# A change to a kernel

A Trainium2 kernel in raw Bass. Each change is traced through the code before it is run; then its result is given, and at the end why.

## The inputs

From the reference program:

~~~python
kernel_name = 'mk_perceiver_d1_seqx_r2_0f4abe'
~~~

The reference program's inputs, by name, type and shape:

~~~text
x: float32 [16, 64, 512]
ctx_1024: float32 [16, 512, 512]
L0_xattn_Wq: float32 [512, 512]
L0_xattn_bq: float32 [512]
L0_xattn_Wk: float32 [512, 512]
L0_xattn_bk: float32 [512]
L0_xattn_Wv: float32 [512, 512]
L0_xattn_bv: float32 [512]
L0_attn_x_proj_w: float32 [1024, 512]
L0_attn_dt_proj_w: float32 [1024, 512]
L0_attn_dt_proj_b: float32 [1024]
L0_attn_A_log: float32 [1024, 16]
L0_attn_D: float32 [1024]
L0_attn_B_proj_w: float32 [16, 512]
L0_attn_C_proj_w: float32 [16, 512]
L0_attn_conv_w: float32 [1024, 1, 4]
L0_attn_conv_b: float32 [1024]
L0_attn_out_proj_w: float32 [512, 1024]
L0_ffn_gate_weight: float32 [16, 512]
L0_ffn_e_bias: float32 [16]
L0_ffn_gate_proj: float32 [16, 256, 512]
L0_ffn_up_proj: float32 [16, 256, 512]
L0_ffn_down_proj: float32 [16, 512, 256]
~~~

## The kernel

This version passes the check below. Parts that the changes do not touch are left out, as marked.

~~~python
from contextlib import ExitStack
import concourse.bass as bass
from concourse import mybir
ALU = mybir.AluOpType
ACT = mybir.ActivationFunctionType
F32 = mybir.dt.float32
F32R = mybir.dt.float32r
AX_X = mybir.AxisListType.X
P = 128
D = 512
DC = D // P
T = 64
NB = 16
S_CTX = 512
KEYS = S_CTX // 2
KC = KEYS // P
G = 4
GB = NB // G
GT = GB * T
NT = GT // P
NU = 2 * GB
TI = T // 2
H = 8
DH = D // H
Q = H * TI
QB = Q // P
DI = 1024
NBK = DI // P
NS = 16
SW = NBK * GT
TAPS = 4
E = 16
TOPK = 4
I = 256
IC = I // P
NG = 4
PIECES = 2
RAW = 5
CA = G - 1
JA = E * CA
JOBS = JA + E
SCAN_FROM = 4
SCAN_JOBS = 39
OUT_JOB = SCAN_FROM + SCAN_JOBS + 1
BK_PER_NORM = 512 // (NT * P)
EPS = 1e-5
RESET = 1e30
C_BQ = 0
C_BV = C_BQ + DC
C_DTB = C_BV + DC
C_CW = C_DTB + NBK
C_CB = C_CW + NBK * TAPS
C_D = C_CB + NBK
C_A = C_D + NBK
C_BK = C_A + NBK * NS
C_EB = C_BK + DC * H
C_T4 = C_EB + E
C_T16 = C_T4 + NG * NG
C_ID = C_T16 + E * E
C_END = C_ID + P
def job(j):
    return (j // CA, j // CA, j % CA) if j < JA else (E + j - JA, j - JA, G - 1)
def first_job(c):
    return c if c < CA else JA
def x_item(j):
    return j + 2 * min(j + 1, CA) + (2 if j >= JA else 0)
def y_item(j):
    return j + (1 if j >= OUT_JOB else 0)
def last_job(k):
    return CA * (k + 1) - 1 if k < E else JA + k - E
def splits(j):
    out = []
    for k in range(1, 2 * E):
        f = CA * k if k < E else JA + k - E
        at = (max(f - 4, -1), f - 3) if k <= E else (f - 2, f - 2)
        out += [(k, p) for p in range(PIECES) if at[p] == j]
    return out
SCAN_PARTS = 4
STATS_UNIT = 3
def scan_parts(j):
    return [(q // SCAN_PARTS, q % SCAN_PARTS) for q in range(SCAN_PARTS, NS * SCAN_PARTS)
            if SCAN_FROM + (q - SCAN_PARTS) * SCAN_JOBS // ((NS - 1) * SCAN_PARTS) == j]
def perceiver_block(nc, x, ctx_t, ctx_n, wq_t, wk, wv_t, xp_t, dt_t, bc_t, ow_t, gate_t,
                    eg_t, eu_t, ed_t, params, bc_dram, out):
    with ExitStack() as es:
        def sb(name, cols, dtype=F32, stack=es):
            return stack.enter_context(nc.sbuf_tensor(name, [P, cols], dtype))
        def sem(name):
            return es.enter_context(nc.semaphore(name))
        xs_ = sb("x_tokens", G * NT * D)
        xs = xs_[:, :].rearrange("p (n d) -> p n d", d=D)
        nrm_ = sb("normed", 2 * NT * D)
        nrm = nrm_[:, :].rearrange("p (n d) -> p n d", d=D)
        sb8 = nrm_[0:H, 0:NU * Q].rearrange("p (u h i) -> p u h i", u=NU, h=H)
        bcT = nrm_[0:2 * NS, 0:GT]
        comb_ = sb("comb", G * NT * E)
        xT_ = sb("normed_t", DC * GT)
        xT = xT_[:, :].rearrange("p (c t) -> p c t", c=DC)
        ow_ = sb("out_w", NBK * D)
        ow = ow_[:, :].rearrange("p (k d) -> p k d", k=NBK)
        dA_ = sb("decay", 2 * SW)
        dA = [dA_[:, s * SW:(s + 1) * SW] for s in range(2)]
        hs_ = sb("state", SW)
        acc_ = sb("y_acc", SW)
        acc = acc_[:, :].rearrange("p (k t) -> p k t", k=NBK)
        del_1 = sb("delta_odd", SW)
        u_1 = sb("u_odd", SW)
        bcs_ = sb("bc_bcast", 4 * GT)
        bcs = [bcs_[:, s * 2 * GT:(s + 1) * 2 * GT].rearrange("p (w t) -> p w t", w=2) for s in range(2)]
        par = sb("params", C_END)
        gwt_ = sb("gate_weights", DC * E)
        gwt = gwt_[:, :].rearrange("p (c n) -> p c n", c=DC)
        ident = par[:, C_ID:C_ID + P]
        lgs = [sb(f"route_logits_{c}", NT * E)[:, :] for c in range(G)]
        sc, sfc, gs = (sb(f"route_{n}", NT * E)[:, :] for n in ("score", "choice", "group"))
        st_ = sb("stats", 6 * G * NT)
        mv_ = sb("mean_var", 2 * NT)
        rstd = sb("rstd", NT)
        mv1_ = sb("mean_var_x", 2 * G * NT)
        rstd1 = sb("rstd_x", G * NT)
        nmax = sb("neg_max", 2 * QB)
        rsum = sb("row_sum", 2 * QB)
        ones8 = sb("ones", 1)
        epsc = sb("eps", 1)
        with ExitStack() as early:
            ctx_ = sb("ctx", 2 * (DC * KEYS + KC * D), stack=early)
            ctxT = [ctx_[:, s * 2048:s * 2048 + 1024].rearrange("p (c k) -> p c k", c=DC) for s in range(2)]
            ctxN = [ctx_[:, s * 2048 + 1024:s * 2048 + 2048].rearrange("p (j d) -> p j d", j=KC) for s in range(2)]
            w_ = sb("attn_weights", 3 * DC * D, stack=early)
            wq, wkt, wv = (w_[:, k * 2048:(k + 1) * 2048].rearrange("p (c d) -> p c d", c=DC) for k in range(3))
            pp_ = sb("probs", 4 * QB * KEYS, stack=early)
            prob = [pp_[:, s * 512:(s + 1) * 512].rearrange("p (b k) -> p b k", b=QB) for s in range(2)]
            probT = [pp_[:, 1024 + s * 512:1536 + s * 512].rearrange("p (j q) -> p j q", j=KC) for s in range(2)]
            qT_ = sb("q_t", DC * GT, stack=early)
            qT = qT_[:, :].rearrange("p (m t) -> p m t", m=DC)
            del_0 = sb("delta_even", SW, stack=early)
            u_0 = sb("u_even", SW, stack=early)
            XP = GB * (T + TAPS - 1)
            xi_ = sb("conv_in", 2 * 2 * XP, stack=early)
            xi = [xi_[:, s * 2 * XP:(s + 1) * 2 * XP].rearrange("p (k t) -> p k t", t=T + TAPS - 1) for s in range(2)]
            bcw_ = sb("bc_weights", DC * 2 * NS, stack=early)
            bcw = bcw_[:, :].rearrange("p (c n) -> p c n", c=DC)
            QT_ = sb("queries_ctx", NU * DC * Q, stack=early)
            QT = QT_[:, :].rearrange("p (u c q) -> p u c q", u=NU, c=DC)
            dtw = QT_[:, 0:4096].rearrange("p (c n) -> p c n", c=DC)
            xp = QT_[:, 4096:8192].rearrange("p (c n) -> p c n", c=DC)
            sp_tmp = QT_[:, 0:SW]
            th_tmp = QT_[:, SW:2 * SW]
        del_s = [del_0[:, :], del_1[:, :]]
        u_s = [u_0[:, :], u_1[:, :]]
        dlt, u = ([a.rearrange("p (k t) -> p k t", k=NBK) for a in v] for v in (del_s, u_s))
        raw = [sb(f"raw_w{q}", 1024)[:, :] for q in range(3)]
        def gate_up_slot(s):
            return [[sb(f"w_{n}{p}_{s}", 1024, F32R)[:, :].rearrange("p (c i) -> p c i", c=DC) for p in range(PIECES)]
                    for n in ("hi", "lo")]
        def input_slot(s):
            return [sb(f"x_{n}_{s}", DC * GT, F32R)[:, :] for n in ("hi", "lo")]
        def down_slot(s):
            return sb(f"w_down_{s}", IC * D)[:, :].rearrange("p (i d) -> p i d", i=IC)
        w_gu = [gate_up_slot(0)]
        xm = [input_slot(0), input_slot(1)]
        hid = [sb(f"hidden_{s}", IC * GT)[:, :] for s in range(2)]
        w_dn = [down_slot(0)]
        w_gu.append(gate_up_slot(1))
        xm.append(input_slot(2))
        w_dn.append(down_slot(1))
        raw += [sb(f"raw_w{q}", 1024)[:, :] for q in range(3, RAW)]
        rank_ = sb("rank_scratch", 2 * NT * E * E)
        rk1, rk2 = (rank_[:, k * NT * E * E:(k + 1) * NT * E * E] for k in range(2))
        bank = [es.enter_context(nc.psum_tensor(f"bank{i}", [P, 512], F32)) for i in range(8)]
        X = [(bank[0], bank[1]), (bank[2], bank[3])]
        Y = [(bank[4], bank[5]), (bank[6], bank[7])]
        par_in = sem("params_in")
        x_in = sem("x_in")
        xr_in = sem("x_rest_in")
        sw_in = sem("small_w_in")
        wq_in = sem("wq_in")
        wk_in = sem("wk_in")
        wv_in = sem("wv_in")
        ctxT_in = [sem(f"ctx_t_in{s}") for s in range(2)]
        ctxN_in = [sem(f"ctx_n_in{s}") for s in range(2)]
        dtw_in = sem("dt_w_in")
        xpw_in = sem("xp_w_in")
        ow_in = sem("out_w_in")
        raw_in = [sem(f"raw_w_in{q}") for q in range(RAW)]
        down_in = [sem(f"down_w_in{s}") for s in range(2)]
        bc_in = [sem(f"bc_in{s}") for s in range(2)]
        bc_out = sem("bc_written")
        out_done = sem("out_done")
        act_step = sem("act_step")
        dve_step = sem("dve_step")
        aexp = sem("a_exp")
        ones_rdy = sem("constants_ready")
        pad_rdy = sem("conv_pads_ready")
        var_rdy = sem("var_ready")
        std_rdy = sem("std_ready")
        nrm_rdy = sem("norm_ready")
        a_full = sem("bankA_full")
        a_free = sem("bankA_free")
        d_full = sem("bankD_full")
        d_free = sem("bankD_free")
        sb8_rdy = sem("qbk_ready")
        q_full = sem("ctx_queries_full")
        q_free = sem("ctx_queries_copied")
        s_full = sem("scores_full")
        nm_rdy = sem("neg_max_ready")
        p_exp = sem("probs_exp")
        sum_rdy = sem("sum_inverted")
        p_nrm = sem("probs_normed")
        t_full = sem("probsT_full")
        t_copied = sem("probsT_copied")
        x1_rdy = sem("attn_added")
        bc_rdy = sem("bc_ready")
        conv_done = sem("conv_done")
        sp_rdy = sem("softplus_ready")
        tanh_rdy = sem("tanh_ready")
        dl_rdy = sem("delta_ready")
        ys_rdy = sem("y_started")
        da_rdy = sem("decay_ready")
        scan_rd = sem("decay_read")
        step_done = sem("scan_step_done")
        w_hi_rdy = sem("w_hi_ready")
        w_rdy = sem("w_split")
        xt_rdy = sem("experts_x_t_ready")
        xm_rdy = sem("experts_x_split")
        lg_rdy = sem("logits_ready")
        x_full = sem("x_pair_full")
        x_free = sem("x_pair_free")
        th_rdy = sem("tanh_gate_ready")
        h_rdy = sem("hidden_ready")
        y_full = sem("y_pair_full")
        y_free = sem("y_pair_free")
        out_rdy = sem("out_ready")
        SOFT = 2
        TAIL = 2
        LEAD = 4
        NORM_A = DC // BK_PER_NORM
        QPAIRS = DC * DC // 2
        ATTN_A = DC + 2 * NU + DC
        PROJ_A = 1 + NBK
        GROUP_A = 2 * NORM_A + ATTN_A + PROJ_A
        CONV_JOBS = [NORM_A + ATTN_A + NORM_A + 1 + NBK // 2 + g * GROUP_A for g in range(G)]
        class Count:
            n = 0
        def ctx_read(n):
            return NORM_A + n // NU * GROUP_A + DC + 2 * (n % NU + 1)
        block = es.enter_context(nc.Block())
        @block.sync
        def _(sp):
            def load_ctx_t(n):
                if n < G * NU:
                    if n >= 2:
                        sp.wait_ge(s_full, n - 1)
                    sp.dma_start(ctxT[n % 2], ctx_t[n // 2, n % 2].rearrange("(c p) k -> p c k", p=P))\
                      .then_inc(ctxT_in[n % 2], 16)
            def load_ctx_n(n):
                if n < G * NU:
                    if n >= 2:
                        sp.wait_ge(a_full, ctx_read(n - 2))
                    rows = ctx_n[n // 2].rearrange("(j p two) d -> two p j d", p=P, two=2)
                    sp.dma_start(ctxN[n % 2], rows[n % 2]).then_inc(ctxN_in[n % 2], 16)
            def load_proj(g):
                sp.wait_ge(x1_rdy, g + 1)
                sp.dma_start(dtw, dt_t.rearrange("(c p) n -> p c n", p=P)).then_inc(dtw_in, 16)
                sp.dma_start(xp, xp_t.rearrange("(c p) n -> p c n", p=P)).then_inc(xpw_in, 16)
            def store_bc(g):
                sp.wait_ge(bc_rdy, g + 1)
                sp.dma_start(bc_dram[g], bcT).then_inc(bc_out, 16)
                sp.wait_ge(bc_out, 16 * (g + 1))
            def load_bc(k):
                if k >= 2:
                    sp.wait_ge(step_done, k - 1)
                src = bc_dram[k // NS].rearrange("(w s) t -> s w t", w=2)[k % NS]
                sp.dma_start(bcs[k % 2], src.unsqueeze(0).to_broadcast([P, 2, GT])).then_inc(bc_in[k % 2], 16)
            def load_raw(q):
                if q < 2 * E * PIECES:
                    if q >= RAW:
                        sp.wait_ge(w_rdy, q - RAW + 1)
                    elif q == 0:
                        sp.wait_ge(x1_rdy, G)
                    elif q == 3:
                        sp.wait_ge(ys_rdy, G)
                    w = (eg_t, eu_t)[q % 2][q // 2 % E]
                    sp.dma_start(raw[q % RAW].rearrange("p (c i) -> p c i", c=DC),
                                 w.rearrange("(c p) i -> p c i", p=P)).then_inc(raw_in[q % RAW], 16)
            def load_down(k):
                if k < 2 * E:
                    if k == 1:
                        sp.wait_ge(ys_rdy, G)
                    elif k >= 2:
                        sp.wait_ge(y_full, y_item(last_job(k - 2)) + 1)
                    sp.dma_start(w_dn[k % 2], ed_t[k % E].rearrange("(c p) d -> p c d", p=P)).then_inc(down_in[k % 2], 16)
            def store_out(first, end, ready):
                sp.wait_ge(out_rdy, ready)
                sp.dma_start(out[first * P:end * P].rearrange("(n p) d -> p n d", p=P), xs[:, first:end, :])\
                  .then_inc(out_done, 16)
            sp.dma_start(par[:, :], params).then_inc(par_in, 16)
            x_v = x.rearrange("(n p) d -> p n d", p=P)
            sp.dma_start(xs[:, 0:NT, :], x_v[:, 0:NT, :]).then_inc(x_in, 16)
            sp.dma_start(wq, wq_t.rearrange("(c p) e -> p c e", p=P)).then_inc(wq_in, 16)
            sp.dma_start(wkt, wk.rearrange("(c p) e -> p c e", p=P)).then_inc(wk_in, 16)
            load_ctx_t(0)
            load_ctx_t(1)
            load_ctx_n(0)
            sp.dma_start(wv, wv_t.rearrange("(c p) e -> p c e", p=P)).then_inc(wv_in, 16)
            sp.dma_start(xs[:, NT:, :], x_v[:, NT:, :]).then_inc(xr_in, 16)
            sp.dma_start(bcw, bc_t.rearrange("(c p) e -> p c e", p=P)).then_inc(sw_in, 16)
            sp.dma_start(gwt, gate_t.rearrange("(c p) e -> p c e", p=P)).then_inc(sw_in, 16)
            sp.dma_start(ow, ow_t.rearrange("(k p) d -> p k d", p=P)).then_inc(ow_in, 16)
            for n in range(1, NU + 1):
                load_ctx_t(n + 1)
                load_ctx_n(n)
            load_proj(0)
            store_bc(0)
            load_bc(0)
            load_bc(1)
            for g in range(G - 1):
                for s in range(LEAD):
                    load_bc(g * NS + s + 2)
                for k in range(NU):
                    n = (g + 1) * NU + k + 1
                    load_ctx_t(n + 1)
                    load_ctx_n(n)
                    load_bc(g * NS + LEAD + k + 2)
                for s in range(LEAD + NU + 2, LEAD + NU + TAIL + 2):
                    load_bc(g * NS + s)
                load_proj(g + 1)
                for s in range(LEAD + NU + TAIL + 2, NS):
                    load_bc(g * NS + s)
                if g + 1 == G - 1:
                    load_raw(0)
                    load_raw(1)
                    load_raw(2)
                    load_down(0)
                store_bc(g + 1)
                load_bc((g + 1) * NS)
                load_bc((g + 1) * NS + 1)
            for q in range(3, RAW + PIECES):
                load_raw(q)
            load_down(1)
            load_bc((G - 1) * NS + 2)
            for j in range(-1, JOBS):
                for k, p in splits(j):
                    load_raw(k * PIECES + p + RAW)
                if j >= 1 and last_job(job(j - 1)[0]) == j - 1:
                    load_down(job(j - 1)[0] + 2)
                for state, part in scan_parts(j):
                    if part == SCAN_PARTS - 1 and state + 2 < NS:
                        load_bc((G - 1) * NS + state + 2)
            store_out(0, CA * NT, 1)
            store_out(CA * NT, G * NT, 2)
            sp.wait_ge(out_done, 32)
        @block.tensor
        def _(pe):
            ja, jd, norms = Count(), Count(), Count()
            def job_a():
                if ja.n >= 2:
                    pe.wait_ge(a_free, ja.n - 1)
                ja.n += 1
                return bank[6 + (ja.n - 1) % 2]
            def job_d():
                if jd.n >= 2:
                    pe.wait_ge(d_free, jd.n - 1)
                jd.n += 1
                return bank[4 + (jd.n - 1) % 2]
            def norm_transposes(first, n):
                norms.n += 1
                pe.wait_ge(nrm_rdy, norms.n)
                for c0 in range(0, DC, BK_PER_NORM):
                    b = job_a()
                    for c in range(BK_PER_NORM):
                        for t in range(n):
                            mm = pe.transpose(b[:, (c * n + t) * P:(c * n + t + 1) * P],
                                              nrm[:, first + t, (c0 + c) * P:(c0 + c + 1) * P], ident)
                    mm.then_inc(a_full, 1)
            def attn_prep(g):
                if g == 0:
                    pe.wait_ge(wq_in, 16)
                pe.wait_ge(a_free, ja.n)
                for m in range(DC):
                    b = job_a()
                    for c in range(DC):
                        mm = pe.matmul(b[:, 0:GT], wq[:, c, m * P:(m + 1) * P], xT[:, c, :],
                                       start=(c == 0), stop=(c == DC - 1))
                    mm.then_inc(a_full, 1)
                pe.wait_ge(a_free, ja.n)
                b = job_d()
                for m in range(DC):
                    mm = pe.matmul(b[0:H, 0:GT], par[:, C_BK + m * H:C_BK + (m + 1) * H], qT[:, m, :],
                                   start=(m == 0), stop=(m == DC - 1))
                mm.then_inc(d_full, 1)
                if g == 0:
                    pe.wait_ge(wk_in, 16)
                for c in range(DC):
                    for mp in range(DC // 2):
                        n = g * QPAIRS + c * DC // 2 + mp
                        if n >= 2:
                            pe.wait_ge(q_free, n - 1)
                        pair = X[n % 2]
                        for k in range(2):
                            m = 2 * mp + k
                            for hh in range(2):
                                r = slice(hh * DH, (hh + 1) * DH)
                                mm = pe.matmul(pair[hh][:, k * GT:(k + 1) * GT], wkt[r, m, c * P:(c + 1) * P],
                                               qT[r, m, :], start=True, stop=True)
                        mm.then_inc(q_full, 1)
                pe.wait_ge(q_free, (g + 1) * QPAIRS)
                pe.wait_ge(sb8_rdy, g + 1)
            def scores(g, k):
                n = g * NU + k
                pe.wait_ge(ctxT_in[n % 2], 16 * (n // 2 + 1))
                if n >= 2:
                    pe.wait_ge(p_exp, n - 1)
                for qb in range(QB):
                    o = bank[n % 2][:, qb * KEYS:(qb + 1) * KEYS]
                    for c in range(DC):
                        pe.matmul(o, QT[:, k, c, qb * P:(qb + 1) * P], ctxT[n % 2][:, c, :], start=(c == 0), stop=False)
                    mm = pe.matmul(o, sb8[:, k, qb * 4:(qb + 1) * 4, :], ones8[0:H, :].to_broadcast([H, KEYS]),
                                   start=False, stop=True)
                mm.then_inc(s_full, 1)
            def probs_t(g, k):
                n = g * NU + k
                pe.wait_ge(p_nrm, n + 1)
                if n >= 2:
                    pe.wait_ge(t_copied, n - 1)
                for j in range(KC):
                    for qb in range(QB):
                        mm = pe.transpose(bank[2 + n % 2][:, j * Q + qb * P:j * Q + (qb + 1) * P],
                                          prob[n % 2][:, qb, j * P:(j + 1) * P], ident)
                mm.then_inc(t_full, 1)
            def weighted_ctx(g, k):
                n = g * NU + k
                pe.wait_ge(t_copied, n + 1)
                pe.wait_ge(ctxN_in[n % 2], 16 * (n // 2 + 1))
                for half in range(2):
                    b = job_a()
                    for cc in range(2):
                        c = 2 * half + cc
                        for j in range(KC):
                            mm = pe.matmul(b[:, cc * Q:(cc + 1) * Q], ctxN[n % 2][:, j, c * P:(c + 1) * P],
                                           probT[n % 2][:, j, :], start=(j == 0), stop=(j == KC - 1))
                    mm.then_inc(a_full, 1)
            def attention(g):
                attn_prep(g)
                scores(g, 0)
                for k in range(NU):
                    if k + 1 < NU:
                        scores(g, k + 1)
                    if k >= 1:
                        weighted_ctx(g, k - 1)
                    probs_t(g, k)
                weighted_ctx(g, NU - 1)
                if g == 0:
                    pe.wait_ge(wv_in, 16)
                pe.wait_ge(a_free, ja.n)
                for m in range(DC):
                    b = job_a()
                    for hh in range(2):
                        h = 2 * m + hh
                        for c in range(DC):
                            mm = pe.matmul(b[hh * DH:(hh + 1) * DH, 0:GT], wv[:, c, h * DH:(h + 1) * DH],
                                           QT[:, :, c, h * TI:(h + 1) * TI], start=(c == 0), stop=(c == DC - 1))
                    mm.then_inc(a_full, 1)
                pe.wait_ge(a_free, ja.n)
                for t in range(NT):
                    b = job_d()
                    for m in range(DC):
                        mm = pe.transpose(b[:, m * P:(m + 1) * P], qT[:, m, t * P:(t + 1) * P], ident)
                    mm.then_inc(d_full, 1)
            def projections(g):
                if g == 0:
                    pe.wait_ge(sw_in, 32)
                pe.wait_ge(a_free, ja.n)
                b = job_a()
                for c in range(DC):
                    mm = pe.matmul(b[0:2 * NS, 0:GT], bcw[:, c, :], xT[:, c, :], start=(c == 0), stop=(c == DC - 1))
                mm.then_inc(a_full, 1)
                for w, landed in ((dtw, dtw_in), (xp, xpw_in)):
                    pe.wait_ge(landed, 16 * (g + 1))
                    for k in range(0, NBK, 2):
                        b = job_a()
                        for kk in range(2):
                            for c in range(DC):
                                mm = pe.matmul(b[:, kk * GT:(kk + 1) * GT], w[:, c, (k + kk) * P:(k + kk + 1) * P],
                                               xT[:, c, :], start=(c == 0), stop=(c == DC - 1))
                        mm.then_inc(a_full, 1)
            def out_proj(g):
                if g == 0:
                    pe.wait_ge(ow_in, 16)
                pe.wait_ge(step_done, NS * (g + 1))
                for t in range(NT):
                    b = job_d()
                    for k in range(NBK):
                        mm = pe.matmul(b[:, :], acc[:, k, t * P:(t + 1) * P], ow[:, k, :],
                                       start=(k == 0), stop=(k == NBK - 1))
                    mm.then_inc(d_full, 1)
            def x_pair(n):
                if n >= 2:
                    pe.wait_ge(x_free, n - 1)
                return X[n % 2]
# ... lines 501 to 517 left out
            def split_matmul(o, w, x, chunks):
                terms = [(a, b, k) for a, b in ((0, 0), (0, 1), (1, 0)) for k in range(chunks)]
                for q, (a, b, k) in enumerate(terms):
                    mm = pe.matmul(o, w[a](k), x[b](k), start=(q == 0), stop=(q == len(terms) - 1))
                return mm
            def gate_up(j):
                k, e, c = job(j)
                b = x_pair(x_item(j))
                if first_job(c) == j:
                    pe.wait_ge(xm_rdy, c + 1)
                x_parts = [(lambda q, v=v: v[:, q * GT:(q + 1) * GT]) for v in xm[c % CA]]
                for p in range(PIECES):
                    pe.wait_ge(w_rdy, k * PIECES + p + 1)
                    for i in range(IC):
                        w_parts = [(lambda q, v=v: v[p][:, q, i * P:(i + 1) * P]) for v in w_gu[k % 2]]
                        mm = split_matmul(b[p][:, i * GT:(i + 1) * GT], w_parts, x_parts, DC)
                mm.then_inc(x_full, 1)
            def y_pair(n):
                if n >= 2:
                    pe.wait_ge(y_free, n - 1)
                return Y[n % 2]
# ... lines 539 to 551 left out
            def last_out_proj():
                b = y_pair(y_item(OUT_JOB) - 1)
                pe.wait_ge(step_done, NS * G)
                for t in range(NT):
                    for k in range(NBK):
                        mm = pe.matmul(b[t][:, :], acc[:, k, t * P:(t + 1) * P], ow[:, k, :],
                                       start=(k == 0), stop=(k == NBK - 1))
                mm.then_inc(y_full, 1)
# ... lines 560 to 585 left out
        def _(act):
            ja, chain, norms = Count(), Count(), Count()
            def step(ins):
                chain.n += 1
                ins.then_inc(act_step, 1)
                act.wait_ge(act_step, chain.n)
            def job_a():
                ja.n += 1
                act.wait_ge(a_full, ja.n)
                return bank[6 + (ja.n - 1) % 2]
            def norm_std(n, var=mv_, std=rstd, first=0):
                norms.n += 1
                act.wait_ge(var_rdy, norms.n)
                v = var[:, :].rearrange("p (n k) -> p n k", k=2)
                act.activation(std[:, first:first + n], v[:, first:first + n, 1], ACT.Sqrt, bias=epsc[:, 0:1])\
                   .then_inc(std_rdy, 1)
            def norm_copy(dst, n):
                flat = dst.rearrange("p c t -> p (c t)")
                for c in range(DC // BK_PER_NORM):
                    b = job_a()
                    act.activation(flat[:, c * 512:(c + 1) * 512], b[:, :], ACT.Copy).then_inc(a_free, 1)
            def attn_prep(g):
                for m in range(DC):
                    b = job_a()
                    o = qT[:, m, :].rearrange("p (b two i) -> p b i two", two=2, i=TI)
                    act.activation(o, b[:, 0:GT].rearrange("p (b i two) -> p b i two", two=2, i=TI), ACT.Identity,
                                   bias=par[:, C_BQ + m:C_BQ + m + 1], scale=DH ** -0.5).then_inc(a_free, 1)
                lead = list(range(2, LEAD + 2)) if g > 0 else []
                if len(lead) > DC:
                    scan_decay(g - 1, lead.pop(0))
                for c in range(DC):
                    q = QT[:, :, c, :].rearrange("p u (mp k hh i) -> p mp hh k u i", mp=2, k=2, hh=2)
                    for mp in range(DC // 2):
                        n = g * QPAIRS + c * DC // 2 + mp
                        act.wait_ge(q_full, n + 1)
                        for hh in range(2):
                            ins = act.activation(q[:, mp, hh], X[n % 2][hh][:, :].rearrange("p (k u i) -> p k u i", k=2, u=NU),
                                                 ACT.Copy)
                        ins.then_inc(q_free, 1)
                    if lead:
                        scan_decay(g - 1, lead.pop(0))
                assert not lead
            def exps(n):
                act.wait_ge(nm_rdy, n + 1)
                if n >= 2:
                    act.wait_ge(t_full, n - 1)
                for qb in range(QB):
                    ins = act.activation(prob[n % 2][:, qb, :], bank[n % 2][:, qb * KEYS:(qb + 1) * KEYS], ACT.Exp,
                                         bias=nmax[:, n % 2 * QB + qb:n % 2 * QB + qb + 1],
                                         accum_out=rsum[:, n % 2 * QB + qb:n % 2 * QB + qb + 1])
                ins.then_inc(p_exp, 1)
            def normalise(n):
                act.wait_ge(sum_rdy, n + 1)
                for qb in range(QB):
                    ins = act.activation(prob[n % 2][:, qb, :], prob[n % 2][:, qb, :], ACT.Copy,
                                         scale=rsum[:, n % 2 * QB + qb:n % 2 * QB + qb + 1])
                ins.then_inc(p_nrm, 1)
            def keep_ctx(k):
                for half in range(2):
                    b = job_a()
                    act.activation(QT[:, k, 2 * half:2 * half + 2, :].rearrange("p c q -> p (c q)"), b[:, :], ACT.Copy)\
                       .then_inc(a_free, 1)
            def copy_probs(n):
                act.wait_ge(t_full, n + 1)
                if n >= 2:
                    act.wait_ge(a_full, ctx_read(n - 2))
                act.activation(probT[n % 2].rearrange("p j q -> p (j q)"), bank[2 + n % 2][:, :], ACT.Copy)\
                   .then_inc(t_copied, 1)
            def attn_end():
                for m in range(DC):
                    b = job_a()
                    o = qT[:, m, :].rearrange("p (b i two) -> p b i two", two=2, i=TI)
                    act.activation(o, b[:, 0:GT].rearrange("p (b two i) -> p b i two", two=2, i=TI), ACT.Identity,
                                   bias=par[:, C_BV + m:C_BV + m + 1]).then_inc(a_free, 1)
            def proj_bc(g):
                b = job_a()
                act.activation(bcT, b[0:2 * NS, 0:GT], ACT.Copy).then_inc(a_free, 1)
                act.wait_ge(a_free, ja.n)
                act.nop().then_inc(bc_rdy, 1)
            def proj_dt(g, k0):
                b = job_a()
                for k in range(2):
                    ins = act.activation(dlt[g % 2][:, k0 + k, :], b[:, k * GT:(k + 1) * GT], ACT.Identity,
                                         bias=par[:, C_DTB + k0 + k:C_DTB + k0 + k + 1])
                ins.then_inc(a_free, 1)
            def proj_x(g, k0):
                n = g * NBK // 2 + k0 // 2
                b = job_a()
                act.wait_ge(pad_rdy, 1)
                if n >= 2:
                    act.wait_ge(conv_done, n - 1)
                act.activation(xi[n % 2][:, :, TAPS - 1:], b[:, :].rearrange("p (k t) -> p k t", t=T), ACT.Copy)
                for kk in range(2):
                    k = k0 + kk
                    w = C_CW + k * TAPS + TAPS - 1
                    ins = act.activation(u[g % 2][:, k, :], b[:, kk * GT:(kk + 1) * GT], ACT.Identity,
                                         bias=par[:, C_CB + k:C_CB + k + 1], scale=par[:, w:w + 1])
                ins.then_inc(a_free, 1)
            def softplus(g):
                act.wait_ge(a_free, CONV_JOBS[g])
                step(act.activation(sp_tmp, del_s[g % 2], ACT.Abs))
                step(act.activation(sp_tmp, sp_tmp, ACT.Exp, scale=-1.0))
                act.activation(sp_tmp, sp_tmp, ACT.Ln, bias=1.0).then_inc(sp_rdy, 1)
            def silu(g):
                act.wait_ge(conv_done, (g + 1) * NBK // 2)
                act.activation(th_tmp, u_s[g % 2], ACT.Tanh, scale=0.5).then_inc(tanh_rdy, 1)
            def y_start(g):
                act.wait_ge(dl_rdy, g + 1)
                if g > 0:
                    act.wait_ge(d_full, (g + 1) * (1 + NT) + g * NT)
                for k in range(NBK):
                    ins = act.activation(acc[:, k, :], th_tmp[:, k * GT:(k + 1) * GT], ACT.Copy,
                                         scale=par[:, C_D + k:C_D + k + 1])
                ins.then_inc(ys_rdy, 1)
                act.wait_ge(ys_rdy, g + 1)
            def scan_decay(g, j, first=0, end=NBK):
                n = g * NS + j
                if j == 0 and first == 0:
                    act.wait_ge(dl_rdy, g + 1)
                if n >= 2 and first == 0:
                    act.wait_ge(scan_rd, n - 1)
                for k in range(first, end):
                    c = C_A + k * NS + j
                    ins = act.activation(dA[n % 2][:, k * GT:(k + 1) * GT], dlt[g % 2][:, k, :], ACT.Exp,
                                         scale=par[:, c:c + 1])
                if end == NBK:
                    ins.then_inc(da_rdy, 1)
            def attention_units(g):
                for k in range(NU):
                    n = g * NU + k
                    if n == STATS_UNIT:
                        norm_std((G - 1) * NT, mv1_, rstd1, NT)
                    exps(n)
                    if g > 0:
                        scan_decay(g - 1, LEAD + k + 2, 0, NBK // 2)
                    normalise(n)
                    if k >= 1:
                        keep_ctx(k - 1)
                    if g > 0:
                        scan_decay(g - 1, LEAD + k + 2, NBK // 2)
                    copy_probs(n)
                keep_ctx(NU - 1)
            def split_hi(k, p):
                q = k * PIECES + p
                act.wait_ge(raw_in[q % RAW], 16 * (q // RAW + 1))
                if k >= 2:
                    act.wait_ge(x_full, x_item(last_job(k - 2)) + 1)
                act.activation(w_gu[k % 2][0][p].rearrange("p c i -> p (c i)"), raw[q % RAW], ACT.Copy).then_inc(w_hi_rdy, 1)
            def prepare(c):
                n = x_item(first_job(c)) - 2
                act.wait_ge(x_full, n + 1)
                for k in range(2):
                    ins = act.activation(xT_[:, k * 512:(k + 1) * 512], X[n % 2][k][:, :], ACT.Copy)
                    ins = act.activation(xm[c % CA][0][:, k * 512:(k + 1) * 512], X[n % 2][k][:, :], ACT.Copy)
                ins.then_inc(xt_rdy, 1)
                if c + 1 < CA:
                    norm_std(NT)
                act.wait_ge(x_full, n + 2)
                act.activation(lgs[c], X[(n + 1) % 2][0][:, 0:NT * E], ACT.Exp, scale=-1.0).then_inc(lg_rdy, 1)
            def gate_tanh(j):
                n = x_item(j)
                act.wait_ge(x_full, n + 1)
                if j >= 2:
                    act.wait_ge(y_full, y_item(j - 2) + 1)
                act.activation(hid[j % 2], X[n % 2][0][:, :], ACT.Tanh, scale=0.5).then_inc(th_rdy, 1)
            def projections(g):
                late = list(range(LEAD + NU + TAIL + 1, NS)) if g > 0 else []
                norm_std(NT)
                if g + 1 == G:
                    norm_std(NT)
                norm_copy(xT, NT)
                proj_bc(g)
                for k in range(0, NBK, 2):
                    proj_dt(g, k)
                    if late:
                        scan_decay(g - 1, late.pop(0))
                assert not late
                if SOFT == 0:
                    softplus(g)
                for k in range(0, NBK, 2):
                    proj_x(g, k)
                    if k == 2 * (SOFT - 1):
                        softplus(g)
                if g == G - 1:
                    prepare(0)
                    for p in range(PIECES):
                        split_hi(0, p)
                silu(g)
                if g + 1 < G:
                    norm_copy(xT, NT)
            act.wait_ge(par_in, 16)
            act.activation(par[:, C_A:C_A + NBK * NS], par[:, C_A:C_A + NBK * NS], ACT.Exp).then_inc(aexp, 1)
            act.wait_ge(ones_rdy, 1)
            norm_std(NT, mv1_, rstd1)
            norm_copy(xT, NT)
            attn_prep(0)
            attention_units(0)
            attn_end()
            projections(0)
            for g in range(G - 1):
                scan_decay(g, 0)
                scan_decay(g, 1)
                y_start(g)
                attn_prep(g + 1)
                attention_units(g + 1)
                for s in range(LEAD + NU + 2, LEAD + NU + TAIL + 1):
                    scan_decay(g, s)
                attn_end()
                projections(g + 1)
            scan_decay(G - 1, 0)
            scan_decay(G - 1, 1)
            y_start(G - 1)
            for j in range(-1, JOBS):
                if j >= 0 and j + 1 < JOBS and first_job(job(j + 1)[2]) == j + 1:
                    prepare(job(j + 1)[2])
                if j == -1:
                    gate_tanh(0)
                for k, p in splits(j):
                    split_hi(k, p)
                if 0 < j + 1 < JOBS:
                    gate_tanh(j + 1)
                if j == -1:
                    scan_decay(G - 1, 2)
                if j == OUT_JOB + 1:
                    norm_std(NT)
                for state, part in scan_parts(j):
                    if part == 1 and state + 2 < NS:
                        scan_decay(G - 1, state + 2)
        @block.vector
        def _(dve):
            jd, chain, norms, stats = Count(), Count(), Count(), Count()
            def step(ins):
                chain.n += 1
                ins.then_inc(dve_step, 1)
                dve.wait_ge(dve_step, chain.n)
            def job_d():
                jd.n += 1
                dve.wait_ge(d_full, jd.n)
                return bank[4 + (jd.n - 1) % 2]
            def norm_stats(tile0, n, var=mv_, std=rstd, first=0):
                for t in range(n):
                    step(dve.bn_stats(st_[:, 6 * t:6 * t + 6], xs[:, tile0 + t, :]))
                for t in range(n):
                    ins = dve.bn_aggr(var[:, 2 * (first + t):2 * (first + t) + 2], st_[:, 6 * t:6 * t + 6])
                stats.n += 1
                ins.then_inc(var_rdy, 1)
                dve.wait_ge(std_rdy, stats.n)
                step(dve.reciprocal(std[:, first:first + n], std[:, first:first + n]))
            def norm_apply(tile0, slot, var=mv_, std=rstd, first=0):
                for t in range(NT):
                    q = first + t
                    ins = dve.tensor_scalar(nrm[:, slot + t, :], xs[:, tile0 + t, :], var[:, 2 * q:2 * q + 1],
                                            std[:, q:q + 1], ALU.subtract, ALU.mult)
                norms.n += 1
                ins.then_inc(nrm_rdy, 1)
                dve.wait_ge(nrm_rdy, norms.n)
            def norm(tile0, slot):
                norm_stats(tile0, NT)
                norm_apply(tile0, slot)
            def key_bias(g):
                b = job_d()
                dve.wait_ge(bc_out, 16 * g) if g else None
                v = b[0:H, 0:GT].rearrange("p (u i) -> p u i", u=NU).unsqueeze(2).to_broadcast([H, NU, H, TI])
                m = ident[0:H, 0:H].unsqueeze(1).unsqueeze(3).to_broadcast([H, NU, H, TI])
                dve.tensor_tensor(sb8, v, m, ALU.mult).then_inc(d_free, 1)
                dve.wait_ge(d_free, jd.n)
                dve.nop().then_inc(sb8_rdy, 1)
            def neg_max(n):
                dve.wait_ge(s_full, n + 1)
                dve.tensor_reduce(nmax[:, n % 2 * QB:(n % 2 + 1) * QB],
                                  bank[n % 2][:, :].rearrange("p (b k) -> p b k", b=QB), AX_X, ALU.max,
                                  negate=True).then_inc(nm_rdy, 1)
            def add_tiles(g):
                for t in range(NT):
                    b = job_d()
                    tile = xs[:, g * NT + t, :]
                    dve.tensor_tensor(tile, tile, b[:, :], ALU.add).then_inc(d_free, 1)
                dve.wait_ge(d_free, jd.n)
            def conv(g, k0):
                n = g * NBK // 2 + k0 // 2
                dve.wait_ge(a_free, CONV_JOBS[g] + k0 // 2 + 1)
                for q in range(TAPS - 1):
                    for kk in range(2):
                        k = k0 + kk
                        v = u[g % 2][:, k, :].rearrange("p (b t) -> p b t", b=GB)
                        w = par[:, C_CW + k * TAPS + q:C_CW + k * TAPS + q + 1]
                        src = xi[n % 2][:, kk * GB:(kk + 1) * GB, q:q + T]
                        ins = dve.scalar_tensor_tensor(out=v, in0=src, scalar=w, in1=v, op0=ALU.mult, op1=ALU.add)
                    if q < TAPS - 2:
                        step(ins)
                ins.then_inc(conv_done, 1)
            def scan_inputs(g):
                d = del_s[g % 2]
                dve.wait_ge(sp_rdy, g + 1)
                step(dve.scalar_tensor_tensor(out=d, in0=d, scalar=0.0, in1=sp_tmp, op0=ALU.max, op1=ALU.add))
                dve.wait_ge(tanh_rdy, g + 1)
                step(dve.scalar_tensor_tensor(out=th_tmp, in0=th_tmp, scalar=1.0, in1=u_s[g % 2],
                                              op0=ALU.add, op1=ALU.mult))
                step(dve.scalar_tensor_tensor(out=u_s[g % 2], in0=th_tmp, scalar=0.5, in1=d,
                                              op0=ALU.mult, op1=ALU.mult))
                first = dlt[g % 2].rearrange("p k (b t) -> p (k b) t", t=T)[:, :, 0:1]
                dve.memset(first, RESET).then_inc(dl_rdy, 1)
                dve.wait_ge(dl_rdy, g + 1)
            def invert_sums(n):
                dve.wait_ge(p_exp, n + 1)
                rs = rsum[:, n % 2 * QB:(n % 2 + 1) * QB]
                dve.reciprocal(rs, rs).then_inc(sum_rdy, 1)
            def scan_step(g, j, unit=None, parts=range(SCAN_PARTS)):
                n = g * NS + j
                h = hs_[:, :]
                h3 = h.rearrange("p (k t) -> p k t", k=NBK)
                bs, cs = (bcs[n % 2][:, w, :].unsqueeze(1).to_broadcast([P, NBK, GT]) for w in range(2))
                if 0 in parts:
                    dve.wait_ge(bc_in[n % 2], 16 * (n // 2 + 1))
                    step(dve.tensor_tensor(h3, u[g % 2], bs, ALU.mult))
                if unit is not None:
                    invert_sums(unit)
                if 1 in parts:
                    dve.wait_ge(da_rdy, n + 1)
                    dve.tensor_tensor_scan(h, dA[n % 2], h, 0.0, ALU.mult, ALU.add).then_inc(scan_rd, 1)
                    dve.wait_ge(scan_rd, n + 1)
                if 2 in parts:
                    step(dve.tensor_tensor(h3, h3, cs, ALU.mult))
                if 3 in parts:
                    if j == 0:
                        dve.wait_ge(ys_rdy, g + 1)
                    dve.tensor_tensor(acc_[:, :], acc_[:, :], h, ALU.add).then_inc(step_done, 1)
                    dve.wait_ge(step_done, n + 1)
            def rank(out, v, n, tie):
                gt = rk1[:, 0:NT * n * n].rearrange("p (t i j) -> p t i j", t=NT, i=n)
                eq = rk2[:, 0:NT * n * n].rearrange("p (t i j) -> p t i j", t=NT, i=n)
                for t in range(NT):
                    mine = v[:, t, :].unsqueeze(2).to_broadcast([P, n, n])
                    other = v[:, t, :].unsqueeze(1).to_broadcast([P, n, n])
                    dve.tensor_tensor(gt[:, t], other, mine, ALU.is_gt)
                    ins = dve.tensor_tensor(eq[:, t], other, mine, ALU.is_equal)
                step(ins)
                ties = tie.unsqueeze(1).to_broadcast([P, NT, n * n])
                flat = [r[:, 0:NT * n * n].rearrange("p (t q) -> p t q", t=NT) for r in (rk1, rk2)]
                step(dve.tensor_tensor(flat[1], flat[1], ties, ALU.mult))
                step(dve.tensor_tensor(flat[0], flat[0], flat[1], ALU.add))
                step(dve.tensor_reduce(out, rk1[:, 0:NT * n * n].rearrange("p (r j) -> p r j", j=n), AX_X, ALU.add))
            def prepare_norm(c):
                if c == 1:
                    dve.wait_ge(bc_out, 16 * G)
                norm(c * NT, (c + 1) % 2 * NT)
            def prepare_input(c):
                n = x_item(first_job(c)) - 2
                dve.wait_ge(xt_rdy, c + 1)
                for k in range(2):
                    v = slice(k * 512, (k + 1) * 512)
                    ins = dve.tensor_tensor(xm[c % CA][1][:, v], X[n % 2][k][:, :], xm[c % CA][0][:, v], ALU.subtract)
                ins.then_inc(x_free, 1)
                dve.wait_ge(x_free, n + 1)
                dve.nop().then_inc(xm_rdy, 1)
            def free_logits(c):
                dve.wait_ge(lg_rdy, c + 1)
                dve.nop().then_inc(x_free, 1)
# ... lines 944 to 973 left out
            def split_lo(k, p):
                q = k * PIECES + p
                dve.wait_ge(w_hi_rdy, q + 1)
                hi, lo = (v[p].rearrange("p c i -> p (c i)") for v in w_gu[k % 2])
                dve.tensor_tensor(lo, raw[q % RAW], hi, ALU.subtract).then_inc(w_rdy, 1)
            def hidden(j):
                b = X[x_item(j) % 2]
                dve.wait_ge(th_rdy, j + 1)
                o = hid[j % 2]
                step(dve.scalar_tensor_tensor(out=o, in0=o, scalar=1.0, in1=b[0][:, :], op0=ALU.add, op1=ALU.mult))
                dve.tensor_tensor(o, o, b[1][:, :], ALU.mult).then_inc(x_free, 1)
                dve.wait_ge(x_free, x_item(j) + 1)
                dve.nop().then_inc(h_rdy, 1)
            def add_expert(j):
                k, e, c = job(j)
                n = y_item(j)
                dve.wait_ge(y_full, n + 1)
                for t in range(NT):
                    tile = xs[:, c * NT + t, :]
                    w = (c * NT + t) * E + e
                    ins = dve.scalar_tensor_tensor(out=tile, in0=Y[n % 2][t][:, :], scalar=comb_[:, w:w + 1],
                                                   in1=tile, op0=ALU.mult, op1=ALU.add)
                ins.then_inc(y_free, 1)
                dve.wait_ge(y_free, n + 1)
            def add_last_scan():
                n = y_item(OUT_JOB) - 1
                dve.wait_ge(y_full, n + 1)
                for t in range(NT):
                    tile = xs[:, CA * NT + t, :]
                    ins = dve.tensor_tensor(tile, tile, Y[n % 2][t][:, :], ALU.add)
                ins.then_inc(y_free, 1)
                dve.wait_ge(y_free, n + 1)
# ... lines 1006 to 1013 left out
            dve.wait_ge(aexp, 1)
            step(dve.tensor_scalar(par[:, C_A:C_A + NBK * NS], par[:, C_A:C_A + NBK * NS], -1.0, None, ALU.mult))
            dve.wait_ge(x_in, 16)
            norm_stats(0, NT, mv1_, rstd1)
# ... lines 1018 to 1034 left out
            for g in range(G - 1):
                for s in range(LEAD):
                    if s == LEAD - 2:
                        key_bias(g + 1)
                    if s > 0:
                        scan_step(g, s)
                for k in range(NU):
                    n = (g + 1) * NU + k
                    neg_max(n)
                    scan_step(g, LEAD + k, n)
                for s in range(TAIL):
                    scan_step(g, LEAD + NU + s)
                add_tiles(g + 1)
                dve.nop().then_inc(x1_rdy, 1)
# ... lines 1049 to 1051 left out
                else:
                    prepare_norm(0)
                for s in range(LEAD + NU + TAIL, NS):
                    scan_step(g, s)
                for k in range(0, NBK, 2):
# ... lines 1057 to 1093 left out
def kernel(**inputs):
# ... lines 1095 to 1098 left out
    def cols(v, n):
        return v.reshape(n, P, -1).transpose(1, 0, 2).reshape(P, -1)
# ... lines 1101 to 1125 left out
    for name, v in data.items():
        v = np.ascontiguousarray(v)
        arrays[f"in_{name}"] = v
        args.append(nc.dram_tensor(f"in_{name}", v.shape, F32, kind="ExternalInput").ap())
    args.append(nc.dram_tensor("bc_scratch", (G, 2 * NS, GT), F32, kind="Internal").ap())
    args.append(nc.dram_tensor("out_0", (G * GT, D), F32, kind="ExternalOutput").ap())
# ... lines 1132 to 1135 left out
~~~

## The check

Each version is built for the chip and then run in the instruction-level simulator with its race detector on. The run must end, and the outputs must be finite and agree with the reference within bounds. A version can fail by a data race, a semaphore race, a deadlock, NaN or inf, wrong values, a read of memory that it has not written, or a refusal by the build. The simulator fills memory that was never written with NaN and refuses most reads of bytes that still belong to an earlier tile.

## Change 1, to the kernel above

~~~diff
--- before.py
+++ after.py
@@ -231,9 +231,9 @@
         y_full = sem("y_pair_full")
         y_free = sem("y_pair_free")
         out_rdy = sem("out_ready")
-        SOFT = 2
+        SOFT = 0
         TAIL = 2
-        LEAD = 4
+        LEAD = 5
         NORM_A = DC // BK_PER_NORM
         QPAIRS = DC * DC // 2
         ATTN_A = DC + 2 * NU + DC
~~~

### Trace

1. Hunks, in order.
   - `SOFT = 2` becomes 0. This moves `softplus(g)` on ScalarE ahead of every `proj_x`; it touches `sp_tmp`, `del_s` and `sp_rdy`.
   - `LEAD = 4` becomes 5. This shifts the ranges over scan states on SP, ScalarE and VectorE; it touches `dA`, `bcs`, `bc_in`, `da_rdy`, `scan_rd`, `step_done`, the place of `key_bias`, and `load_bc` indices into `bc_dram`.
   - `TAIL` stays 2, with NU = 8 and NS = 16.

2. Does the early softplus overwrite live weights? `sp_tmp` is QT columns 0 to 2047, inside `dtw` (0 to 4095). `softplus` first runs `act.wait_ge(a_free, CONV_JOBS[g])`. For g = 0, with NORM_A = 2 and ATTN_A = 4+16+4 = 24, that is 2+24+2+1+4 = 33, which includes all four dt jobs. Each ScalarE dt read followed PE's `a_full`, so every `dtw` matmul is over and `dlt` is written. `xp` starts at column 4096 and is not touched. The test `k == 2 * (SOFT - 1)` compares with -2 and never fires, so softplus runs once per group. `th_tmp` is still written only in `silu`, after the conv waits. This hunk closes on that `a_free` wait.

3. ScalarE decays for g-1 = 0.
   - States 0 and 1 come before `y_start`.
   - `lead = list(range(2, LEAD + 2))` is [2,3,4,5,6]. Its length 5 exceeds DC = 4, so `scan_decay(0,2)` runs first and 3 to 6 follow the four c trips. `assert not lead` holds.
   - Units k = 0..7 give 7 to 14, and `range(15,16)` gives 15.
   - `late` is `range(16,16)`, empty.

   All 16 states appear once, in order.

4. VectorE steps for g = 0. The lead loop covers s = 0..4, with `key_bias(1)` before step 3 and steps 1 to 4 run. Units run 5 to 12 and the tail runs 13 and 14. After `x1_rdy`, `range(15,16)` runs 15. Step 0's caller is in omitted code. These printed counts match ScalarE.

5. Can the new lead make a circle? Decay 2 waits `scan_rd >= 1` (step 0), and decay 6 waits `scan_rd >= 5` (step 4). VectorE reaches step 3 after `key_bias`, which needs PE's D job. PE issues that before the query pairs, after the ScalarE `a_free` copies that also precede decay 2. Step 4 comes before `neg_max(8)`, so no wait points back at decay 6. No cycle appears.

6. SP loads for g = 0.
   - `for s in range(LEAD)` with `load_bc(g * NS + s + 2)` loads 2 to 6.
   - The units load `LEAD + k + 2`: 7 to 14.
   - Next comes `for s in range(LEAD + NU + 2, LEAD + NU + TAIL + 2)`, now `range(15, 17)`: loads 15 and 16. Before the change it was `range(14, 16)`.
   - The following `range(17, NS)` is empty.

   Does load 16 still belong to group 0?

7. It does not. `load_bc(16)` waits `step_done >= 15`, which step 14 satisfies, so it does not block. Then `bc_dram[k // NS]` is `bc_dram[1]`, state row 0 with its w = 1 row. The only printed writer of that plane is `store_bc(1)`, further on in the same SP stream, after `load_proj(1)` and its `x1_rdy` wait. The tensor is `bc_scratch`, kind Internal, so nothing fills it from outside. The load therefore reads DRAM bytes not yet written, on every schedule.

8. Further effects of the extra load.
   - `load_bc((g + 1) * NS)` is still issued after `store_bc(1)`, so item 16 is loaded twice into `bcs[0]`. No `bc_in` wait separates the two DMAs. The Trainium skill's DMA page says DMAs through one queue are not ordered in their writes.
   - `bc_in[0]` has 8·16 = 128 from items 0, 2, ..., 14. The stray load takes it to 144, exactly what `scan_step(1,0)` waits for (16·(8+1)). That wait can thus be met by the stray load.
   - `store_bc(1)` waits only `bc_rdy`, which does not cover the stray read of `bc_dram[1]`.

   Data-race conditions follow, and NaN could reach the state. All of them need a later access than the first read.

9. The middle group g = 1 repeats this with item 32 and `bc_dram[2]`, and the last trip g = 2 with item 48 and `bc_dram[3]`. Storage sizes are unchanged.

10. Ranking. The read of unwritten `bc_scratch` at item 16 is certain and comes first, before the store it would race with and before the second load into `bcs[0]`. The races in step 8 are the nearest alternative label, then NaN. The forecast is a failure by a read of never-written memory.

Verdict before the run: it reads memory that it has not written, or goes out of bounds (chance of passing: 2 in 100).

### Result

The version produced NaN or inf.

~~~text
NonfiniteError: bc_scratch has 65536 nan elements, 100%
~~~

## Trying a fix

Step 7 found it: item 16, from range(15, 17), reads bc_dram[1] in bc_scratch before store_bc(1). The message's 65536 elements are that load's broadcast, 128 × 2 × 256, all NaN. The repair stops this loop at NS; items 32 and 48 share it.

~~~diff
--- before.py
+++ after.py
@@ -323,5 +323,5 @@
                     load_ctx_n(n)
                     load_bc(g * NS + LEAD + k + 2)
-                for s in range(LEAD + NU + 2, LEAD + NU + TAIL + 2):
+                for s in range(LEAD + NU + 2, min(LEAD + NU + TAIL + 2, NS)):
                     load_bc(g * NS + s)
                 load_proj(g + 1)
~~~

Each trip now loads states 2 to 15 once, and the next group's first two states only after store_bc, so bc_in counts match scan_step again. Load 15 waits for step 13, which comes before x1_rdy, so no circle forms there. Both new constants stay. The remaining risk is the early softplus or a left-out VectorE line that depends on SOFT or LEAD; the printed waits cover both, so a pass is likely. Chance of passing: 90 in 100.

The patched version passed the check.

The run confirms that bounding the load loop at NS cures the fault with `SOFT = 0` and `LEAD = 5` both kept; the patched version was not run on a chip. It adds no more order than needed and gives up nothing of the change. "The printed waits cover both" rests partly on left-out VectorE lines. By the printed ranges `TAIL = 1` would also end the loads at state 15, but that was not run.

## Why change 1 failed

The deciding rule comes from the code: a group's plane may be loaded only after its `store_bc`. Before the change, `LEAD = 4` gave `range(14, 16)`, which ended at the group's last state. A chip would be at risk too (not run): the stray load can raise `bc_in[0]` to the awaited value before the proper load lands. The Trainium skill's DMA page warns of a related case, two DMAs in flight that share one semaphore.

The trace in hindsight. The cause was right, but the predicted kind was not: the run reported NaN, not a refused read of unwritten memory. Steps 6 and 7 decided it.

Step 2, "`th_tmp` is still written only in `silu`", is false: `scan_inputs` also writes it with `out=th_tmp`. Step 8, "All of them need a later access than the first read", holds for NaN that reaches the state, but it misses that the first read can itself be reported as NaN. Step 10, "then NaN", ranks it too late for the same reason.

Step 4 left the caller of step 0 to omitted lines. The result settles that the unwritten read surfaces as NaN. The double load and early semaphore count of step 8 stay unconfirmed by any run; the patched version has neither, as item 16 is loaded once.

To carry over. When a lead or tail constant shifts split load loops, recompute each range's last index against the group size NS: an index past it selects the next group's plane, here before its `store_bc`, and adds an extra semaphore count.
